# A change to a kernel

A Trainium2 kernel in raw Bass. Each change is traced through the code before it is run; then its result is given, and at the end why.

## The inputs

From the reference program:

~~~python
kernel_name = 'mk_gnn_preln_d4_gnn_r64_570b59'
~~~

The reference program's inputs, by name, type and shape:

~~~text
x: float32 [100000, 64]
src: int32 [25000]
dst: int32 [25000]
edge_attr_32: float32 [25000, 32]
L0_gnn_W_msg_w: float32 [64, 160]
L0_gnn_W_msg_b: float32 [64]
L0_gnn_W_w: float32 [128, 160]
L0_gnn_W_b: float32 [128]
L0_gnn_a: float32 [128, 1]
L1_gnn_fc_w: float32 [64, 64]
L1_gnn_fc_b: float32 [64]
L2_gnn_W1: float32 [64, 64]
L2_gnn_b1: float32 [64]
L2_gnn_W2: float32 [64, 64]
L2_gnn_b2: float32 [64]
L3_gnn_W1: float32 [64, 64]
L3_gnn_b1: float32 [64]
L3_gnn_W2: float32 [64, 64]
L3_gnn_b2: float32 [64]
~~~

## The kernel

This version passes the check below. Parts that the changes do not touch are left out, as marked.

~~~python
from contextlib import ExitStack
import concourse.bass as bass
from concourse import mybir
from concourse.alu_op_type import AluOpType as ALU
F32 = mybir.dt.float32
F16 = mybir.dt.float16
I32 = mybir.dt.int32
U8 = mybir.dt.uint8
ACT = mybir.ActivationFunctionType
AX = mybir.AxisListType
P = 128
N = 100000
E = 25000
F = 64
EF = 32
HQ = 98
TILES = 2 * HQ
HE = HQ * P
EPAD = TILES * P
COLS = TILES * F
ROWS = HE // 256
KP = 64 + ROWS
GP = 4
GROUPS = -(-HQ // GP)
W = GP * P
GT = 4
UR = 1024
NODE_UNITS = -(-N // UR)
HI = 128
LO = 784
HALF = LO // 2
EPS = 1e-5
FAR = 1e30
NOWHERE = float(1 << 20)
BEYOND = 32768.0
LEAD = 12
SHARED = 8
XRING = 4
EARLY = 24
LOCALS = GROUPS
UNITS = LOCALS + NODE_UNITS
LOOK_FRONT = 8
LOOK_SOFT = 14
LOOK_PACE = 8
STAGES = "ABCDEF"
NORMS = "ABD"
TICKS = UNITS + 7
SHARE = dict(A=1.0, B=0.72, C=1.0, D=0.72, E=1.0, F=1.05)
GAP = dict(A=2, B=2, C=2, D=2, E=2, F=0)
QUIET = dict(A=3, B=3, C=3, D=3, E=3, F=4)
def node_ticks(order):
    table, due, done = [], 0.0, 0
    for st, g in order:
        if g == GROUPS - 1:
            due += GAP[st]
        elif g < GROUPS - QUIET[st]:
            due += SHARE[st]
        upto = TICKS if (st, g) == ("F", GROUPS - 5) else min(int(due), TICKS)
        table.append(range(done, upto))
        done = upto
    return table
ORDER = [(st, g) for st in STAGES for g in range(GROUPS)]
TICKS_OF = node_ticks(ORDER)
AHEAD = [t for (st, g), ticks in zip(ORDER, TICKS_OF) for t in ticks if st in "BD" and LOCALS <= t < UNITS]
AHEAD = AHEAD[:len(AHEAD) // 2 * 2]
def own_norm(t):
    return LOCALS <= t < UNITS and t not in AHEAD
def norms_until(t):
    return sum(own_norm(u) for u in range(t))
def pairs_of(g):
    return min(GP, HQ - g * GP)
def need(eng, sem, value, cap=None):
    if isinstance(value, int):
        if value <= 0:
            return
        if cap is not None:
            value = min(value, cap)
    eng.wait_ge(sem, value)
def sems(nc, ctx, prefix, names):
    def made(name, keys):
        return {k: one(f"{prefix}_{name}{k}", ctx, nc) for k in keys}
    out = {}
    for name, _, ring in (n.partition(":") for n in names.split()):
        if ring == "n":
            out[name] = made(name, (1, 2, 3))
        elif ring:
            out[name] = made(name, range(int(ring)))
        else:
            out[name] = one(f"{prefix}_{name}", ctx, nc)
    return out
def one(name, ctx, nc):
    sem = nc.alloc_semaphore(name)
    ctx.phase_sems.append(sem)
    return sem
class Phase:
    def __init__(self, nc):
        self.nc, self.buffers, self.phase_sems = nc, ExitStack(), []
    def enter_context(self, buffer):
        return self.buffers.enter_context(buffer)
    def __enter__(self):
        return self
    def __exit__(self, kind, error, trace):
        if kind is None:
            self.nc.clear_and_free_semaphores(self.phase_sems)
            self.nc.all_engine_barrier()
        self.buffers.close()
def build(nc, A, out):
    with ExitStack() as top:
        def sb(name, shape, dt=F32, ctx=top):
            return ctx.enter_context(nc.sbuf_tensor(name, shape, dt))
        def dram(name, shape, dt=F32):
            return nc.dram_tensor(name, shape, dt).ap()
        bank = [top.enter_context(nc.psum_tensor(f"bank{i}", [P, 512], F32)) for i in range(8)]
        C = dict(
            ident=sb("ident", [P, P]), center=sb("center", [P, P]), mean=sb("mean", [P, P]),
            eps=sb("eps", [P, 1]), wconv=sb("wconv", [P, 4, P]), bias=sb("bias", [P, 4]),
            fc=sb("fc", [P, P]), brow=sb("brow", [2, P]), halves=sb("halves", [2, P]),
            src=sb("src_i", [P, TILES], I32), scat=sb("scat_i", [P, TILES], I32), addr=sb("addr_i", [P, TILES], I32),
# ... lines 119 to 123 left out
        D = dict(
# ... lines 125 to 128 left out
            rows=[dram(f"slot_rows{i}", (P, COLS)) for i in range(5)],
            res=[dram(f"res{i}", (P, COLS)) for i in range(4)], h3=dram("h3_rows", (P, COLS)))
        K = dict(nc=nc, A=A, out=out, bank=bank, C=C, D=D, sb=sb)
        with ExitStack() as early:
# ... lines 133 to 144 left out
def blocks(tile_, rows_):
    return [tile_[h * rows_:h * rows_ + rows_, h * F:h * F + F] for h in range(2)]
def by_tile(a, h):
    return a.rearrange("p (c j h) -> p j h c", j=2, h=2)[:, :, h, :]
def index_phase(K, outer):
    nc, A, C, D, bank = K["nc"], K["A"], K["C"], K["D"], K["bank"]
    H = dict(
# ... lines 152 to 159 left out
    with Phase(nc) as ctx:
        def sb(name, shape, dt=F32):
            return ctx.enter_context(nc.sbuf_tensor(name, shape, dt))
# ... lines 163 to 189 left out
        with nc.Block() as block:
            NE = 4 + 4 + 1
            NW = 8 + 8 + 2 + 2 + 12 + 2 + 2
# ... lines 193 to 195 left out
                def link(ins):
                    n[0] += 1
                    ins.then_inc(s["v"], 1)
                    v.wait_ge(s["v"], n[0])
# ... lines 200 to 232 left out
                def columns(i):
                    got = bank[2 + i][:, 0:256].rearrange("p (j h c) -> p j h c", j=2, h=2)
                    link(v.tensor_copy(by_tile(tf[:, i, :], 0), got[:, :, 0, 0:ROWS]))
                    link(v.tensor_copy(by_tile(tf[:, i, :], 1), got[:, :, 1, 0:ROWS]))
# ... lines 237 to 328 left out
            def _(sp):
                def load(dst_ap, src_ap, sem=s["weights"]):
                    sp.dma_start(dst_ap, src_ap).then_inc(sem, 16)
                def rows_of(a, lo, hi):
                    return a[lo:hi].rearrange("(p c) -> p c", c=256)
                def row_of(a, lo, hi):
                    return a[lo:hi].rearrange("(p c) -> p c", p=1)
# ... lines 336 to 359 left out
                for i, name in enumerate(bc):
                    for h in range(2):
                        if i < 4:
                            load(C["bias"][h * F:h * F + F, i:i + 1], A[name].rearrange("(f o) -> f o", o=1))
                        else:
                            load(C["brow"][h:h + 1, h * F:h * F + F], A[name].rearrange("(o f) -> o f", o=1))
# ... lines 366 to 390 left out
                def columns(i, a):
                    for j in range(2):
                        last = pe.transpose(bank[2 + i][:, 128 * j:128 * j + KP], a[0:KP, 128 * j:128 * j + P], unit)
                    return last
# ... lines 395 to 429 left out
            def _(act):
                act.wait_ge(s["v"], mark["count"])
                act.activation(inv2[0:KP, :], inv2[0:KP, :], ACT.Sqrt).then_inc(s["act"], 1)
                act.wait_ge(s["v"], mark["degree"])
                act.activation(root[:, :, :], root[:, :, :], ACT.Sqrt).then_inc(s["act"], 1)
    return H
def limit(eng, name, rows_):
    reg = eng.alloc_register(name)
    eng.reg_mov(reg, rows_ - 1)
    return reg
def gather_tile(eng, dest, table, bound, index):
    return eng.indirect_dma_start(out=dest, out_offset=None, in_=table,
                                  in_offset=bass.IndirectOffsetOnAxis(ap=index, axis=0),
                                  bounds_check=bound, oob_is_err=False)
def fetch_node_rows(eng, A, C, H, bound, i):
    g = i // (4 * GP)
    k, w, m = g % XRING, pairs_of(g) * P, 2 * pairs_of(g)
    target, j = divmod(i - 4 * GP * g, m)
    t = 2 * GP * g + j
    index, sem = (C["dst"], H["landed"]["xd_in"][k]) if target else (C["src"], H["landed"]["xs_in"][k])
    gather_tile(eng, H["xin"][:, k, target * w + j * F:target * w + j * F + F], A["x"], bound, index[:, t:t + 1]) \
        .then_inc(sem, 16)
def front_phase(K, H):
    nc, A, C, D, bank = K["nc"], K["A"], K["C"], K["D"], K["bank"]
    n, un = GROUPS, len(AHEAD) // 2
    R, RH, XR = 4, 16, XRING
    with Phase(nc) as ctx:
        ctx.phase_sems.extend(H["held"])
        def sb(name, shape, dt=F32):
            return ctx.enter_context(nc.sbuf_tensor(f"fr_{name}", shape, dt))
# ... lines 460 to 467 left out
        h1T, hdT, eT = sb("h1T", [P, W]), sb("hdT", [P, W]), sb("eT", [F, W])
        x2 = sb("x2", [P, 2, W])
        xu, ucent, usq = sb("xu", [P, 3, 2 * W]), sb("ucent", [P, 2 * W]), sb("usq", [P, 2 * W])
        uvar, ulnv, urstd = (sb(a, [P, 16]) for a in ("uvar", "ulnv", "urstd"))
        mean, factor, umean, ufactor = (bank[5][:, 16 * i:16 * i + 16] for i in range(4))
        edge, logit = sb("edge", [P, 2, W // 2]), sb("logit", [2, 2, W])
        s = sems(nc, ctx, "fr", "zeroed hot far hot_d counted tabled logged rooted stored looked kx2:2 kxd:4 kh:2 x2 edges:2 "
                 "mean cent squared var lnv rstd factor hh h1_t hd_t e_t h1T hdT e0T e1T msg logits msg_out logit_out klog:2 "
                 "u_in:3 u_kept:3 umean ucent usq uvar ulnv urstd ufactor uh u_x2")
        s.update(H["landed"])
        def w_of(g):
            return pairs_of(g) * P
        def tiles(g):
            return 2 * pairs_of(g)
        def rows3(a, g):
            return a[:, 0:2 * w_of(g)].rearrange("p (t f) -> p t f", f=F)
        def of_group(a, g):
            return a[:, g * W:g * W + w_of(g)]
        def wide(col, g):
            t = 2 * tiles(g)
            return col[:, 0:t].rearrange("p (t o) -> p t o", o=1).broadcast_to([P, t, F])
        def landed(g):
            return 16 * sum(tiles(j) for j in range(g + 1) if j % XR == g % XR)
        def unit_rows(a):
            return a.rearrange("p (t f) -> p t f", f=F)
        def unit_wide(col):
            return col[:, :].rearrange("p (t o) -> p t o", o=1).broadcast_to([P, 16, F])
        def counts(g):
            first = LEAD + g * SHARED
            return range(first, min(first + SHARED // 2, TILES)), range(first + SHARED // 2, min(first + SHARED, TILES))
        last_count = -(-(TILES - LEAD) // SHARED) - 1
        with nc.Block() as block:
            @block.sync
            def _(sp):
# ... lines 502 to 519 left out
                def load_units(g):
                    if g >= 3:
                        sp.wait_ge(s["u_kept"][g % 3], g // 3 * 16)
                    for j in range(2):
                        first = min((AHEAD[2 * g + j] - LOCALS) * UR, N - UR)
                        sp.dma_start(unit_rows(xu[:, g % 3, j * W:j * W + W]),
                                     A["x"][first:first + UR, :].rearrange("(p r) f -> p r f", r=UR // P)) \
                            .then_inc(s["u_in"][g % 3], 16)
                def keep_units(g):
                    sp.wait_ge(s["u_x2"], g + 1)
                    sp.dma_start(D["nx"][:, 2 * g * W:2 * g * W + 2 * W], xu[:, g % 3, :]).then_inc(s["u_kept"][g % 3], 16)
                def keep_rows(g):
                    k, w = g % XR, w_of(g)
                    sp.wait_ge(s["xd_in"][k], landed(g))
                    sp.dma_start(of_group(D["res"][0], g), xin[:, k, w:2 * w]).then_inc(s["kxd"][k], 16)
                def keep_h(g):
                    sp.wait_ge(s["hh"], g + 1)
                    sp.dma_start(of_group(D["local"][0], g), hh[:, g % 2, 0:w_of(g)]).then_inc(s["kh"][g % 2], 16)
                    sp.wait_ge(s["x2"], g + 1)
                    sp.dma_start(of_group(D["lx"], g), x2[:, g % 2, 0:w_of(g)]).then_inc(s["kx2"][g % 2], 16)
                def keep_logits(g):
                    sp.wait_ge(s["logit_out"], g + 1)
                    m = w_of(g) // 256
                    for h in range(2):
                        sp.dma_start(C["k_logit"][64 * h + 2 * g:64 * h + 2 * g + m, :],
                                     logit[h:h + 1, g % 2, 0:w_of(g)].rearrange("o (c k) -> o c k", k=256)) \
                            .then_inc(s["klog"][g % 2], 16)
# ... lines 547 to 578 left out
            def _(gp):
                bound, bound_t = limit(gp, "x_limit", N), limit(gp, "table_limit", HI * LO)
                for i in range(EARLY, 2 * TILES):
                    g = i // (4 * GP)
                    if i % (4 * GP) == 0 and g >= XR:
                        gp.wait_ge(s["x2"], g - XR + 1)
                        gp.wait_ge(s["kxd"][g % XR], g // XR * 16)
                    fetch_node_rows(gp, A, C, H, bound, i)
# ... lines 587 to 620 left out
                def turn_targets(g):
                    k, w = g % 2, w_of(g)
                    pe.wait_ge(s["h1T"], g + 1)
                    for j in range(pairs_of(g)):
                        last = pe.transpose(bank[4][:, j * P:j * P + P], hh[:, k, w + j * P:w + j * P + P],
                                            C["ident"][:, :])
                    last.then_inc(s["hd_t"], 1)
# ... lines 628 to 659 left out
            def _(act):
                act.preload_act_table_set("natural_log_exp_and_others")
                def hot_d(t):
                    k, c = t % RH, slice(t, t + 1)
                    if t >= 2:
                        act.wait_ge(s["hot_d"], 2 * t - 2)
                    act.activation(d_far[:, t % 2, :], H["io"][:, 0:HI], ACT.Square, bias=H["dhi"][:, c]) \
                        .then_inc(s["far"], 1)
                    act.wait_ge(s["far"], t + 1)
                    if t >= RH:
                        act.wait_ge(s["counted"], t - RH + 1)
                    for a, weight in ((d_h1, H["w1"]), (d_h2, H["w2"])):
                        act.activation(a[:, k, :], d_far[:, t % 2, :], ACT.Relu, bias=weight[:, c], scale=-BEYOND) \
                            .then_inc(s["hot_d"], 1)
                def copies(g):
                    w = w_of(g)
                    act.wait_ge(s["e_t"], g + 1)
                    if g > 0:
                        act.wait_ge(s["msg"], g)
                    act.activation(eT[0:EF, 0:w], bank[6][0:EF, 0:w], ACT.Copy).then_inc(s["e0T"], 1)
                    act.wait_ge(s["h1_t"], g + 1)
                    act.activation(h1T[:, 0:w], bank[4][:, 0:w], ACT.Copy).then_inc(s["h1T"], 1)
                    act.wait_ge(s["hd_t"], g + 1)
                    act.activation(hdT[:, 0:w], bank[4][:, 0:w], ACT.Copy).then_inc(s["hdT"], 1)
                def deviations(g):
                    t, w = 2 * tiles(g), 2 * w_of(g)
                    act.wait_ge(s["cent"], g + 1)
                    act.activation(square[:, 0:w], cent[:, 0:w], ACT.Square).then_inc(s["squared"], 1)
                    if g < un:
                        unit_squares(g)
                    act.wait_ge(s["var"], g + 1)
                    act.activation(lnv[:, 0:t], var[:, 0:t], ACT.Ln, bias=C["eps"][:, 0:1], scale=1.0 / F) \
                        .then_inc(s["lnv"], 1)
                    act.wait_ge(s["lnv"], g + 1)
                    act.activation(rstd[:, 0:t], lnv[:, 0:t], ACT.Exp, scale=-0.5).then_inc(s["rstd"], 1)
                def unit_squares(g):
                    act.wait_ge(s["ucent"], g + 1)
                    act.activation(usq[:, :], ucent[:, :], ACT.Square).then_inc(s["usq"], 1)
                def unit_deviations(g):
                    act.wait_ge(s["uvar"], g + 1)
                    act.activation(ulnv[:, :], uvar[:, :], ACT.Ln, bias=C["eps"][:, 0:1], scale=1.0 / F) \
                        .then_inc(s["ulnv"], 1)
                    act.wait_ge(s["ulnv"], g + 1)
                    act.activation(urstd[:, :], ulnv[:, :], ACT.Exp, scale=-0.5).then_inc(s["urstd"], 1)
                def outputs(g):
                    k, w = g % 2, w_of(g)
                    act.wait_ge(s["logits"], g + 1)
                    if g >= 2:
                        act.wait_ge(s["klog"][k], g // 2 * 32)
                    act.activation(logit[:, k, 0:w], bank[6][0:2, 0:w], ACT.Identity, bias=C["c0"][0:2, 0:1]) \
                        .then_inc(s["logit_out"], 1)
                    act.wait_ge(s["msg"], g + 1)
                    act.activation(of_group(C["keep"], g), bank[7][:, 0:w], ACT.Identity, bias=C["bmsg"][:, 0:1]) \
                        .then_inc(s["msg_out"], 1)
                for t in range(LEAD + SHARED // 2):
# ... lines 715 to 734 left out
            def _(v):
                def hot(t):
                    k = t % R
                    if t >= R:
                        v.wait_ge(s["counted"], t - R + 1)
                    c = slice(t, t + 1)
                    v.tensor_scalar(s_hi[:, k, :], H["io"][:, 0:HI], H["shi"][:, c], None, ALU.is_equal)
                    v.tensor_scalar(s_lo[:, k, :], H["io"][:, :], H["slo"][:, c], None, ALU.is_equal)
                    v.tensor_scalar(d_lo[:, k, :], H["io"][:, :], H["dlo"][:, c], None, ALU.is_equal) \
                        .then_inc(s["hot"], 1)
                def center(g):
                    x = xin[:, g % XR, :]
                    v.wait_ge(s["xs_in"][g % XR], landed(g))
                    v.wait_ge(s["xd_in"][g % XR], landed(g))
                    v.tensor_reduce(mean[:, 0:2 * tiles(g)], rows3(x, g), AX.X, ALU.add).then_inc(s["mean"], 1)
                    v.wait_ge(s["mean"], g + 1)
                    v.scalar_tensor_tensor(rows3(cent, g), wide(mean, g), -1.0 / F, rows3(x, g), ALU.mult, ALU.add) \
                        .then_inc(s["cent"], 1)
                def edge_half(g):
                    w = w_of(g)
                    v.wait_ge(s["e_t"], g + 1)
                    if g > 0:
                        v.wait_ge(s["msg"], g)
                    v.tensor_copy(eT[EF:F, 0:w], bank[6][EF:F, 0:w][:, ::-1]).then_inc(s["e1T"], 1)
                def variance(g):
                    v.wait_ge(s["squared"], g + 1)
                    v.tensor_reduce(var[:, 0:2 * tiles(g)], rows3(square, g), AX.X, ALU.add).then_inc(s["var"], 1)
                def normalise(g):
                    k = g % 2
                    v.wait_ge(s["rstd"], g + 1)
                    if g >= 2:
                        v.wait_ge(s["h1_t"], g - 1)
                        v.wait_ge(s["hd_t"], g - 1)
                        v.wait_ge(s["kh"][k], g // 2 * 16)
                    v.tensor_copy(factor[:, 0:2 * tiles(g)], rstd[:, 0:2 * tiles(g)]).then_inc(s["factor"], 1)
                    v.wait_ge(s["factor"], g + 1)
                    v.scalar_tensor_tensor(rows3(hh[:, k, :], g), rows3(cent, g), 0.0, wide(factor, g), ALU.max, ALU.mult) \
                        .then_inc(s["hh"], 1)
                    v.wait_ge(s["hh"], g + 1)
                    if g >= 2:
                        v.wait_ge(s["kx2"][k], g // 2 * 16)
                    v.tensor_tensor(x2[:, k, 0:w_of(g)], xin[:, g % XR, 0:w_of(g)], hh[:, k, 0:w_of(g)], ALU.add) \
                        .then_inc(s["x2"], 1)
                def unit_center(g):
                    x = unit_rows(xu[:, g % 3, :])
                    v.wait_ge(s["u_in"][g % 3], 32 * (g // 3 + 1))
                    v.tensor_reduce(umean[:, :], x, AX.X, ALU.add).then_inc(s["umean"], 1)
                    v.wait_ge(s["umean"], g + 1)
                    v.scalar_tensor_tensor(unit_rows(ucent[:, :]), unit_wide(umean), -1.0 / F, x, ALU.mult, ALU.add) \
                        .then_inc(s["ucent"], 1)
                def unit_variance(g):
                    v.wait_ge(s["usq"], g + 1)
                    v.tensor_reduce(uvar[:, :], unit_rows(usq[:, :]), AX.X, ALU.add).then_inc(s["uvar"], 1)
                def unit_normalise(g):
                    v.wait_ge(s["urstd"], g + 1)
                    c = unit_rows(ucent[:, :])
                    v.tensor_copy(ufactor[:, :], urstd[:, :]).then_inc(s["ufactor"], 1)
                    v.wait_ge(s["ufactor"], g + 1)
                    v.scalar_tensor_tensor(c, c, 0.0, unit_wide(ufactor), ALU.max, ALU.mult).then_inc(s["uh"], 1)
                    v.wait_ge(s["uh"], g + 1)
                    v.tensor_tensor(xu[:, g % 3, :], xu[:, g % 3, :], ucent[:, :], ALU.add).then_inc(s["u_x2"], 1)
# ... lines 796 to 798 left out
                for t in range(n + 1):
# ... lines 800 to 813 left out
                    if t < n:
                        normalise(t)
                    if t < un:
                        unit_variance(t)
# ... lines 818 to 823 left out
def softmax_phase(K):
    nc, C, D, bank = K["nc"], K["C"], K["D"], K["bank"]
    with Phase(nc) as ctx:
        def sb(name, shape, dt=F32):
            return ctx.enter_context(nc.sbuf_tensor(f"sm_{name}", shape, dt))
# ... lines 829 to 841 left out
                def link(ins):
                    n[0] += 1
                    ins.then_inc(s["v"], 1)
                    v.wait_ge(s["v"], n[0])
                def answered():
                    ask[0] += 1
                    v.wait_ge(s["pe"], ask[0])
# ... lines 849 to 904 left out
                def row(name, a, at):
                    pe.wait_ge(s["v"], mark[name])
                    pe.matmul(bank[0][0:1, 0:KP], a[0:KP, at:at + 1], eye, start=True, stop=True).then_inc(s["pe"], 1)
                def column(name, a, at, to):
                    pe.wait_ge(s["v"], mark[name])
                    pe.matmul(bank[to][0:KP, 0:1], a[0:1, at:at + KP], one_, start=True, stop=True) \
                        .then_inc(s["pe"], 1)
# ... lines 912 to 918 left out
            def _(act):
                act.wait_ge(s["v"], mark["shifted"])
                act.activation(weight[0:KP, :], weight[0:KP, :], ACT.Exp).then_inc(s["act"], 1)
            @block.gpsimd
            def _(gp):
                bound_t = limit(gp, "table_limit_s", HI * LO)
                for t in range(LOOK_FRONT, LOOK_FRONT + LOOK_SOFT):
                    gather_tile(gp, C["found"][:, t, :], D["table"], bound_t, C["look"][:, t:t + 1]) \
                        .then_inc(s["looked"], 16)
                gp.wait_ge(s["looked"], 16 * LOOK_SOFT)
            @block.sync
            def _(sp):
                for h in range(2):
                    sp.dma_start(C["same"][F * h:F * h + F, :], D["same"][h:h + 1, :].broadcast_to([F, HE])) \
                        .then_inc(s["stored"], 16)
                sp.wait_ge(s["v"], mark["att"])
                for h in range(2):
                    sp.dma_start(D["att"][h:h + 1, :].rearrange("o (c k) -> (o c) k", k=256),
                                 share[64 * h:64 * h + ROWS, :]).then_inc(s["stored"], 16)
                sp.wait_ge(s["stored"], 64)
LOCAL_ROWS = (1, 3, 2, 4)
class Nodes:
    def __init__(self, K, ctx):
        def sb(name, r, shape=W):
            return ctx.enter_context(K["nc"].sbuf_tensor(f"node_{name}", [P, r, shape], F32))
        self.x_in, self.x2, self.res, self.x3 = sb("x_in", 3), sb("x2", 2), sb("res", 2), sb("x3", 3)
        self.h1, self.cent = sb("h1", 1), sb("cent", 1)
        self.h = {2: sb("h2", 2), 3: sb("h3", 2)}
        self.act = {2: sb("act2", 1), 3: sb("act3", 1)}
        self.y, self.x4, self.rows = sb("y", 1), sb("x4", 2), sb("rows", 4)
        self.square, self.std = sb("square", 3), sb("std", 2)
        self.mean, self.var, self.lnv, self.rstd = (sb(a, 1, 8) for a in ("mean", "var", "lnv", "rstd"))
        self.s = sems(K["nc"], ctx, "node", "loaded:3 turned x2 res x3 y x4 outT out_rows stored:4 centered:n "
                      "squared:n var:n std:n rstd:n h:n conv1:n act:n conv2:n local_t:4 local_rows:4 mean1 cent1 x2_rows")
    def rows_of(self, a, u):
        first = min((u - LOCALS) * UR, N - UR)
        return a[first:first + UR, :].rearrange("(p r) f -> p r f", r=UR // P)
    def loads(self, u):
        return 16 * (u // 3 + 1)
def node_sync(K, nd, sp):
    s, n, D = nd.s, UNITS, K["D"]
    def load(u):
        need(sp, s["turned"], u - 2)
        if u < LOCALS:
            w = pairs_of(u) * P
            sp.dma_start(nd.x_in[:, u % 3, 0:w], D["lx"][:, u * W:u * W + w]).then_inc(s["loaded"][u % 3], 16)
        elif u in AHEAD:
            at = AHEAD.index(u) * W
            sp.dma_start(nd.x_in[:, u % 3, :], D["nx"][:, at:at + W]).then_inc(s["loaded"][u % 3], 16)
        else:
            sp.dma_start(nd.x_in[:, u % 3, :].rearrange("p (r f) -> p r f", f=F), nd.rows_of(K["A"]["x"], u)) \
                .then_inc(s["loaded"][u % 3], 16)
    def keep_local(kind, u):
        w = pairs_of(u) * P
        sp.wait_ge(s["local_rows"][kind], u + 1)
        sp.dma_start(D["local"][LOCAL_ROWS[kind]][:, u * W:u * W + w], nd.rows[:, kind, 0:w]) \
            .then_inc(s["stored"][kind], 16)
    def write(u):
        i = u - LOCALS
        sp.wait_ge(s["out_rows"], i + 1)
        if u == n - 1:
            sp.wait_ge(s["stored"][(i - 1) % 4], 16 * (LOCALS + (i - 1) // 4 + 1))
        sp.dma_start(nd.rows_of(K["out"], u), nd.rows[:, i % 4, :].rearrange("p (r f) -> p r f", f=F)) \
            .then_inc(s["stored"][i % 4], 16)
    def keep(t):
        if 0 <= t - 4 < LOCALS:
            keep_local(0, t - 4)
            keep_local(2, t - 4)
        if 0 <= t - 6 < LOCALS:
            keep_local(1, t - 6)
            keep_local(3, t - 6)
    def tick(t):
        if t + 2 < n:
            load(t + 2)
        if LOCALS <= t - 7 < n:
            write(t - 7)
    return load, keep, tick
def node_tensor(K, nd, pe):
    s, n, C, bank = nd.s, UNITS, K["C"], K["bank"]
    def local(u):
        return 0 <= u < LOCALS
    def node(u):
        return LOCALS <= u < n
    def turn(src, sem):
        for j in range(GT):
            last = pe.transpose(bank[0][:, j * P:j * P + P], src[:, j * P:j * P + P], C["ident"][:, :])
        last.then_inc(sem, 1)
    def center(i, src, ready, u):
        pe.wait_ge(ready, u + 1)
        need(pe, s["h"][i], u)
        pe.matmul(bank[i][:, :], C["center"][:, :], src, start=True, stop=True).then_inc(s["centered"][i], 1)
    def variance(i, u):
        pe.wait_ge(s["squared"][i], u + 1)
        pe.matmul(bank[4][:, :], C["mean"][:, :], nd.square[:, i - 1, :], start=True, stop=True) \
            .then_inc(s["var"][i], 1)
    def conv1(i, u):
        pe.wait_ge(s["h"][i], u + 1)
        pe.matmul(bank[5 if i == 2 else 1][:, :], C["wconv"][:, 2 * i - 4, :], nd.h[i][:, u % 2, :], start=True, stop=True) \
            .then_inc(s["conv1"][i], 1)
    def conv2(i, u):
        pe.wait_ge(s["act"][i], u + 1)
        pe.matmul(bank[5 if i == 2 else 1][:, :], C["wconv"][:, 2 * i - 3, :], nd.act[i][:, 0, :], start=True, stop=True) \
            .then_inc(s["conv2"][i], 1)
    def first(t):
        if 0 <= t - 3 < n:
            need(pe, s["x3"], t - 3)
            conv1(2, t - 3)
        if 0 <= t - 2 < n:
            need(pe, s["std"][3], min(t - 4, n))
            need(pe, s["std"][2], t - 2)
            variance(2, t - 2)
        if local(t - 3):
            if local(t - 6):
                pe.wait_ge(s["local_rows"][3], t - 5)
            elif local(t - 4):
                pe.wait_ge(s["local_rows"][2], t - 3)
            else:
                pe.wait_ge(s["x2"], t - 1)
            turn(nd.h[2][:, (t - 3) % 2, :], s["local_t"][0])
    def second(t):
        if node(t - 6):
            if t - 2 < n:
                pe.wait_ge(s["x2"], t - 1)
            else:
                pe.wait_ge(s["out_rows"], t - 6 - LOCALS)
            pe.wait_ge(s["x4"], t - 5 - LOCALS)
            turn(nd.x4[:, (t - 6) % 2, :], s["outT"])
        if 0 <= t - 5 < n:
            if node(t - 6):
                pe.wait_ge(s["y"], t - 5 - LOCALS)
            need(pe, s["act"][3], t - 5)
            conv1(3, t - 5)
        if 0 <= t - 4 < n:
            need(pe, s["std"][2], min(t - 1, n))
            need(pe, s["std"][3], t - 4)
            variance(3, t - 4)
        if local(t - 5):
            if local(t - 3):
                pe.wait_ge(s["local_rows"][0], t - 2)
            else:
                pe.wait_ge(s["local_rows"][3], t - 5)
            turn(nd.h[3][:, (t - 5) % 2, :], s["local_t"][1])
        if 0 <= t - 3 < n:
            conv2(2, t - 3)
        if 0 <= t - 1 < n:
            u = t - 1
            if node(t - 6):
                pe.wait_ge(s["out_rows"], t - 5 - LOCALS)
            elif local(t - 5):
                pe.wait_ge(s["local_rows"][1], t - 4)
            elif local(t - 3):
                pe.wait_ge(s["local_rows"][0], t - 2)
            elif local(t - 6):
                pe.wait_ge(s["local_rows"][3], t - 5)
            elif t >= 2:
                pe.wait_ge(s["x2"], t - 1)
            if not own_norm(u):
                pe.wait_ge(s["loaded"][u % 3], nd.loads(u))
            else:
                pe.wait_ge(s["x2_rows"], norms_until(u) + 1)
            turn(nd.x_in[:, u % 3, :], s["turned"])
        if node(t - 5):
            conv2(3, t - 5)
    def third(t):
        if 0 <= t - 3 < n:
            center(3, nd.x3[:, (t - 3) % 3, :], s["x3"], t - 3)
        if local(t - 3):
            pe.wait_ge(s["x2"], t)
            turn(nd.act[2][:, 0, :], s["local_t"][2])
        if 0 <= t - 1 < n:
            center(2, nd.x2[:, (t - 1) % 2, :], s["x2"], t - 1)
        if local(t - 5):
            if local(t - 3):
                pe.wait_ge(s["local_rows"][2], t - 2)
            else:
                pe.wait_ge(s["x2"], t)
            pe.wait_ge(s["act"][3], t - 4)
            turn(nd.act[3][:, 0, :], s["local_t"][3])
    return first, second, third
def node_scalar(K, nd, act):
    s, n, C, bank = nd.s, UNITS, K["C"], K["bank"]
    def local(u):
        return 0 <= u < LOCALS
    def log_var(i, u):
        act.wait_ge(s["var"][i], u + 1)
        need(act, s["h"][i], u)
        act.activation(nd.std[:, i - 2, :], bank[4][:, :], ACT.Ln, bias=C["eps"][:, 0:1]) \
            .then_inc(s["std"][i], 1)
    def deviation(i, u):
        act.wait_ge(s["std"][i], u + 1)
        act.activation(nd.std[:, i - 2, :], nd.std[:, i - 2, :], ACT.Exp, scale=-0.5).then_inc(s["rstd"][i], 1)
    def relu(i, u):
        act.wait_ge(s["conv1"][i], u + 1)
        if local(u - 1):
            act.wait_ge(s["local_t"][i], u)
        if u > 0 and i == 2:
            act.wait_ge(s["conv2"][2], u)
        elif u > LOCALS:
            act.wait_ge(s["conv2"][3], u - LOCALS)
        act.activation(nd.act[i][:, 0, :], bank[5 if i == 2 else 1][:, :], ACT.Relu, bias=C["bias"][:, 2 * i - 4:2 * i - 3]) \
            .then_inc(s["act"][i], 1)
    def squares(i, u):
        act.wait_ge(s["centered"][i], u + 1)
        need(act, s["var"][i], u)
        act.activation(nd.square[:, i - 1, :], bank[i][:, :], ACT.Square).then_inc(s["squared"][i], 1)
    def row_squares(u):
        act.wait_ge(s["cent1"], norms_until(u) + 1)
        act.activation(nd.square[:, 0, :], nd.cent[:, 0, :], ACT.Square).then_inc(s["squared"][1], 1)
    def row_deviation(u):
        i = norms_until(u)
        act.wait_ge(s["var"][1], i + 1)
        act.activation(nd.lnv[:, 0, :], nd.var[:, 0, :], ACT.Ln, bias=C["eps"][:, 0:1], scale=1.0 / F) \
            .then_inc(s["std"][1], 1)
        act.wait_ge(s["std"][1], i + 1)
        act.activation(nd.rstd[:, 0, :], nd.lnv[:, 0, :], ACT.Exp, scale=-0.5).then_inc(s["rstd"][1], 1)
    def local_copy(kind, u):
        act.wait_ge(s["local_t"][kind], u + 1)
        need(act, s["stored"][kind], u * 16)
        act.activation(nd.rows[:, kind, :], bank[0][:, :], ACT.Copy).then_inc(s["local_rows"][kind], 1)
    def begin(t):
        if 0 <= t - 3 < n:
            relu(2, t - 3)
        if 0 <= t - 2 < n:
            log_var(2, t - 2)
    def rest(t):
        if local(t - 3):
            local_copy(0, t - 3)
        if 0 <= t - 2 < n:
            deviation(2, t - 2)
        if LOCALS <= t - 6 < n:
            i = t - 6 - LOCALS
            act.wait_ge(s["outT"], i + 1)
            act.wait_ge(s["stored"][i % 4], 16 * (LOCALS + i // 4))
            act.activation(nd.rows[:, i % 4, :], bank[0][:, :], ACT.Copy).then_inc(s["out_rows"], 1)
        if 0 <= t - 5 < n:
            relu(3, t - 5)
        if 0 <= t - 4 < n:
            log_var(3, t - 4)
        if local(t - 5):
            local_copy(1, t - 5)
        if 0 <= t - 4 < n:
            deviation(3, t - 4)
        if own_norm(t):
            row_squares(t)
        if 0 <= t - 1 < n:
            u = t - 1
            act.wait_ge(s["turned"], u + 1)
            need(act, s["centered"][2], u - 1)
            need(act, s["res"], u - 1)
            act.activation(nd.x2[:, u % 2, :], bank[0][:, :], ACT.Copy).then_inc(s["x2"], 1)
        if 0 <= t - 3 < n:
            squares(3, t - 3)
        if own_norm(t):
            row_deviation(t)
        if local(t - 3):
            local_copy(2, t - 3)
        if 0 <= t - 1 < n:
            squares(2, t - 1)
        if local(t - 5):
            local_copy(3, t - 5)
    return begin, rest
def node_vector(K, nd, v):
    s, n, C, bank = nd.s, UNITS, K["C"], K["bank"]
    def rows3(a):
        return a.rearrange("p (t f) -> p t f", f=F)
    def wide(col):
        return col[:, 0, :].rearrange("p (t o) -> p t o", o=1).broadcast_to([P, 8, F])
    def normalise(i, u):
        v.wait_ge(s["rstd"][i], u + 1)
        h = nd.h[i][:, u % 2, :]
        need(v, s["conv1"][i], u - 1)
        if 0 <= u - 2 < LOCALS:
            v.wait_ge(s["local_t"][i - 2], u - 1)
        v.scalar_tensor_tensor(h, bank[i][:, :], 0.0, nd.std[:, i - 2, :], ALU.max, ALU.mult).then_inc(s["h"][i], 1)
        return h
    def head(t):
        if own_norm(t):
            i, x = norms_until(t), rows3(nd.x_in[:, t % 3, :])
            v.wait_ge(s["loaded"][t % 3], nd.loads(t))
            v.tensor_reduce(nd.mean[:, 0, :], x, AX.X, ALU.add).then_inc(s["mean1"], 1)
            v.wait_ge(s["mean1"], i + 1)
            v.scalar_tensor_tensor(rows3(nd.cent[:, 0, :]), wide(nd.mean), -1.0 / F, x, ALU.mult, ALU.add) \
                .then_inc(s["cent1"], 1)
    def tail(t):
        if 0 <= t - 2 < n:
            u = t - 2
            h = normalise(2, u)
            v.wait_ge(s["h"][2], u + 1)
            v.wait_ge(s["x2"], u + 1)
            v.tensor_tensor(nd.res[:, u % 2, :], nd.x2[:, u % 2, :], h, ALU.add).then_inc(s["res"], 1)
        if 0 <= t - 3 < n:
            u = t - 3
            v.wait_ge(s["conv2"][2], u + 1)
            v.wait_ge(s["res"], u + 1)
            need(v, s["centered"][3], u - 2)
            v.scalar_tensor_tensor(nd.x3[:, u % 3, :], bank[5][:, :], C["bias"][:, 1:2], nd.res[:, u % 2, :],
                                   ALU.add, ALU.add).then_inc(s["x3"], 1)
        if 0 <= t - 4 < n:
            normalise(3, t - 4)
        if own_norm(t):
            v.wait_ge(s["squared"][1], norms_until(t) + 1)
            v.tensor_reduce(nd.var[:, 0, :], rows3(nd.square[:, 0, :]), AX.X, ALU.add).then_inc(s["var"][1], 1)
        if LOCALS <= t - 5 < n:
            u, i = t - 5, t - 5 - LOCALS
            v.wait_ge(s["conv2"][3], i + 1)
            v.wait_ge(s["h"][3], u + 1)
            v.scalar_tensor_tensor(nd.y[:, 0, :], bank[1][:, :], C["bias"][:, 3:4], nd.h[3][:, u % 2, :],
                                   ALU.add, ALU.add).then_inc(s["y"], 1)
            v.wait_ge(s["y"], i + 1)
            v.wait_ge(s["x3"], u + 1)
            need(v, s["outT"], i - 1)
            v.scalar_tensor_tensor(nd.x4[:, u % 2, :], nd.y[:, 0, :], 0.0, nd.x3[:, u % 3, :],
                                   ALU.max, ALU.add).then_inc(s["x4"], 1)
        if own_norm(t):
            i = norms_until(t)
            v.wait_ge(s["rstd"][1], i + 1)
            v.scalar_tensor_tensor(rows3(nd.h1[:, 0, :]), rows3(nd.cent[:, 0, :]), 0.0, wide(nd.rstd),
                                   ALU.max, ALU.mult).then_inc(s["h"][1], 1)
            v.wait_ge(s["h"][1], i + 1)
            v.tensor_tensor(nd.x_in[:, t % 3, :], nd.x_in[:, t % 3, :], nd.h1[:, 0, :], ALU.add) \
                .then_inc(s["x2_rows"], 1)
    return head, tail
def main_phase(K):
    nc, A, C, D, bank = K["nc"], K["A"], K["C"], K["D"], K["bank"]
    R = 4
    with Phase(nc) as ctx:
        def sb(name, r, shape=W):
            return ctx.enter_context(nc.sbuf_tensor(f"mn_{name}", [P, r, shape], F32))
        nd = Nodes(K, ctx)
        ring, aux, rin = sb("ring", R), sb("aux", 2), sb("rin", 3)
        scaled, fcol = sb("scaled", 1), sb("fcol", 2)
        kv = ctx.enter_context(nc.sbuf_tensor("mn_kv", [2, 2, W], F32))
        total, h = sb("total", 2), sb("h", 2)
        mixed, cent, part, square, x = sb("mixed", 1), sb("cent", 2), sb("part", 1), sb("square", 1), sb("x", 3)
        mean, var, lnv, rstd = (sb(a, r, 8) for a, r in (("mean", 1), ("var", 1), ("lnv", 1), ("rstd", 2)))
        tmp = sb("tmp", 1, 2)
        pad, scales, sums = sb("pad", 2, P), sb("scales", 1, 256), sb("sums", 1, 256)
        val, none, partn, hi = (sb(a, 1, TILES) for a in ("val", "none", "partn", "hi"))
        vi = ctx.enter_context(nc.sbuf_tensor("mn_vi", [P, TILES], I32))
        wi = ctx.enter_context(nc.sbuf_tensor("mn_wi", [P, TILES], I32))
        carry = ctx.enter_context(nc.sbuf_tensor("mn_carry", [1, P], F32))
        final = ctx.enter_context(nc.sbuf_tensor("mn_final", [1, P], F32))
        unit = ctx.enter_context(nc.sbuf_tensor("mn_unit", [1, 1], F32))
        keep = C["keep"]
        s = sems(nc, ctx, "mn", "filled:4 kv_in:2 aux_in:2 res_in:3 x_kept:3 fetched:4 gs turned total joined fcol_in:2 scaled product "
                 "mixed back part x mean cent squared var lnv rstd h row res stored h_kept:2 sent looked late late_pe so_kept")
        def w_of(g):
            return pairs_of(g) * P
        def tiles(g):
            return 2 * pairs_of(g)
        def rows3(a, g):
            return a[:, 0:w_of(g)].rearrange("p (t f) -> p t f", f=F)
        def of_group(a, g):
            return a[:, g * W:g * W + w_of(g)]
        def group3(a, g):
            return of_group(a, g).rearrange("p (t f) -> p t f", f=F)
        def wide(col, g, at=0):
            return col[:, at:at + tiles(g)].rearrange("p (t o) -> p t o", o=1).broadcast_to([P, tiles(g), F])
        def scale(col, g):
            return wide(col, g, 2 * GP * g)
        def flat(a):
            return a.rearrange("p (t f) -> (p t) f", f=F)
        n = GROUPS
        order, ticks = ORDER, TICKS_OF
        late_looks = TILES - LOOK_FRONT - LOOK_SOFT
        mark = {}
        def at(st, g):
            return STAGES.index(st) * n + g
        def norm_at(st, g):
            return NORMS.index(st) * n + g
        def x_at(st, g):
            return "ABDF".index(st) * n + g
        def evicted(eng, st, g):
            if st in "CE":
                eng.wait_ge(s["row"], at(st, g) - n + 1)
            elif st == "B":
                eng.wait_ge(s["part"], g + 1)
            else:
                eng.wait_ge(s["x"], x_at(st, g) + 1)
        def turn(i, first):
            return (i - first) // R + 1
        def gathers(i):
            return 16 * sum(tiles(j % n) for j in range(n, i + 1) if j % R == i % R)
        def fcol_uses(i):
            return sum(1 for j in range(i + 1) if j % 2 == i % 2 and order[j][0] != "B")
        def h_uses(i, k):
            return sum(1 for j in range(i) if j % 2 == k and order[j][0] in "AD")
        with nc.Block() as block:
            @block.vector
            def _(v):
# ... lines 1309 to 1354 left out
                def center(st, g, xin):
                    i = norm_at(st, g)
                    v.tensor_reduce(mean[:, 0, 0:tiles(g)], xin, AX.X, ALU.add).then_inc(s["mean"], 1)
                    v.wait_ge(s["mean"], i + 1)
                    v.scalar_tensor_tensor(rows3(cent[:, i % 2, :], g), wide(mean[:, 0, :], g), -1.0 / F, xin,
                                           ALU.mult, ALU.add).then_inc(s["cent"], 1)
# ... lines 1361 to 1400 left out
                def variance(st, g):
                    v.wait_ge(s["squared"], norm_at(st, g) + 1)
                    v.tensor_reduce(var[:, 0, 0:tiles(g)], rows3(square[:, 0, :], g), AX.X, ALU.add) \
                        .then_inc(s["var"], 1)
                def normalise(st, g):
                    i = norm_at(st, g)
                    w = w_of(g)
                    v.wait_ge(s["rstd"], i + 1)
                    if st == "D" or st == "A" and g >= 2:
                        v.wait_ge(s["h_kept"][at(st, g) % 2], 16 * h_uses(at(st, g), at(st, g) % 2))
                    hb = h[:, at(st, g) % 2, :]
                    v.scalar_tensor_tensor(rows3(hb, g), rows3(cent[:, i % 2, :], g), 0.0, wide(rstd[:, i % 2, :], g),
                                           ALU.max, ALU.mult).then_inc(s["h"], 1)
                    v.wait_ge(s["h"], i + 1)
                    if st in "BD":
                        v.tensor_tensor(group3(keep, g), rows3(hb, g), scale(C["f2m"], g), ALU.mult) \
                            .then_inc(s["row"], 1)
                    if st != "D":
                        v.tensor_tensor(x[:, i % 3, 0:w], x[:, i % 3, 0:w], hb[:, 0:w], ALU.add).then_inc(s["res"], 1)
                done, asked = [0], [0]
                def link(ins):
                    done[0] += 1
                    ins.then_inc(s["late"], 1)
                    v.wait_ge(s["late"], done[0])
                def answered():
                    asked[0] += 1
                    v.wait_ge(s["late_pe"], asked[0])
# ... lines 1428 to 1468 left out
                for i, (st, g) in enumerate(order):
# ... lines 1470 to 1481 left out
                    if st in "BD" and g > 0:
                        normalise(st, g - 1)
                    if st == "A" and g > 1:
                        normalise(st, g - 2)
                    if g == n - 1:
                        if st == "A":
                            normalise(st, g - 1)
                        finish(st, g)
                        if st in NORMS:
                            variance(st, g)
                            normalise(st, g)
                        if st == "A":
                            late()
# ... lines 1495 to 1499 left out
            def _(sp):
                def fill(st, g):
# ... lines 1502 to 1510 left out
                    if layer and g == 0:
                        kind = LOCAL_ROWS.index(layer)
                        sp.wait_ge(nd.s["stored"][kind], 16 * LOCALS)
                    sp.dma_start(ring[:, k, 0:w_of(g)], of_group(D["local"][layer], g)).then_inc(s["filled"][k], 16)
                def fill_kv(st, g):
# ... lines 1516 to 1532 left out
                def fill_late(st, g):
# ... lines 1534 to 1536 left out
                    if st in "ABDF":
# ... lines 1538 to 1544 left out
                        if st != "A":
                            last = r - n
                            sp.wait_ge(s["x_kept"][last % 3], 16 * (last // 3 + 1))
                        sp.dma_start(rin[:, r % 3, 0:w_of(g)], of_group(D["res"]["ABDF".index(st)], g)) \
                            .then_inc(s["res_in"][r % 3], 16)
                def store(st, g):
# ... lines 1551 to 1559 left out
                    if st in NORMS:
# ... lines 1561 to 1563 left out
                        else:
                            sp.wait_ge(s["res"], r + 1)
                        sp.dma_start(of_group(D["res"][NORMS.index(st) + 1], g), x[:, r % 3, 0:w_of(g)]) \
                            .then_inc(s["x_kept"][r % 3], 16)
                    if st == "D":
# ... lines 1569 to 1611 left out
            def _(gp):
# ... lines 1613 to 1628 left out
                def send(g):
                    gp.wait_ge(s["row"], at("F", g) - n + 1)
                    for j in range(tiles(g)):
                        t = 2 * GP * g + j
                        gp.indirect_dma_start(
                            out=K["out"], out_offset=bass.IndirectOffsetOnAxis(ap=C["scat"][:, t:t + 1], axis=0),
                            in_=keep[:, t * F:t * F + F], in_offset=None,
                            bounds_check=bound_o, oob_is_err=False).then_inc(s["sent"], 16)
# ... lines 1637 to 1643 left out
                for k in range(4):
                    gp.wait_ge(nd.s["stored"][k], 16 * (LOCALS + (NODE_UNITS - k + 3) // 4))
                for g in range(n):
                    send(g)
                gp.wait_ge(s["sent"], 16 * TILES)
            @block.tensor
            def _(pe):
                weights = dict(B=C["fc"][:, :], C=C["wconv"][:, 0, :], D=C["wconv"][:, 1, :], E=C["wconv"][:, 2, :],
                               F=C["wconv"][:, 3, :])
                first, second, third = node_tensor(K, nd, pe)
                def turn_rows(i, g):
                    pe.wait_ge(s["gs"], i + 1)
                    if i > n:
                        pe.wait_ge(s["mixed"], i - n)
                    for j in range(pairs_of(g)):
                        c = slice(j * P, j * P + P)
                        last = pe.transpose(bank[6][:, c], ring[:, i % R, c], C["ident"][:, :])
                    last.then_inc(s["turned"], 1)
# ... lines 1662 to 1732 left out
            def _(act):
                act.preload_act_table_set("natural_log_exp_and_others")
                begin, rest = node_scalar(K, nd, act)
                def squares(i, g):
                    act.wait_ge(s["cent"], i + 1)
                    act.activation(square[:, 0, 0:w_of(g)], cent[:, i % 2, 0:w_of(g)], ACT.Square) \
                        .then_inc(s["squared"], 1)
                def deviation(i, g):
                    act.wait_ge(s["var"], i + 1)
                    act.activation(lnv[:, 0, 0:tiles(g)], var[:, 0, 0:tiles(g)], ACT.Ln, bias=C["eps"][:, 0:1],
                                   scale=1.0 / F).then_inc(s["lnv"], 1)
                    act.wait_ge(s["lnv"], i + 1)
                    act.activation(rstd[:, i % 2, 0:tiles(g)], lnv[:, 0, 0:tiles(g)], ACT.Exp, scale=-0.5) \
                        .then_inc(s["rstd"], 1)
                def mix(i, st, g):
                    act.wait_ge(s["product"], i - n + 1)
                    w, layer = w_of(g), "CDEF".find(st)
                    if st == "B":
                        act.activation(mixed[:, 0, 0:w], bank[6][:, 0:w], ACT.Copy).then_inc(s["mixed"], 1)
                    else:
                        act.activation(mixed[:, 0, 0:w], bank[6][:, 0:w], ACT.Relu if st in "CE" else ACT.Identity,
                                       bias=C["bias"][:, layer:layer + 1]).then_inc(s["mixed"], 1)
                for i, (st, g) in enumerate(order):
                    if st == "A" and g > 0:
# ... lines 1757 to 1775 left out
_INS = ["x", "src", "dst", "edge_attr_32", "L0_gnn_W_msg_w", "L0_gnn_W_msg_b", "L0_gnn_W_w", "L0_gnn_W_b",
        "L0_gnn_a", "L1_gnn_fc_w", "L1_gnn_fc_b", "L2_gnn_W1", "L2_gnn_b1", "L2_gnn_W2", "L2_gnn_b2",
        "L3_gnn_W1", "L3_gnn_b1", "L3_gnn_W2", "L3_gnn_b2"]
def kernel(**inputs):
# ... lines 1780 to 1785 left out
    for name in _INS:
        a = _np.ascontiguousarray(inputs[name])
        arrays[f"in_{name}_dram"] = a
        args[name] = nc.dram_tensor(f"in_{name}_dram", a.shape, _mybir.dt.from_np(a.dtype),
                                    kind="ExternalInput").ap()
    out = nc.dram_tensor("out_0_dram", (N, F), F32, kind="ExternalOutput").ap()
# ... lines 1792 to 1795 left out
~~~

## The check

Each version is built for the chip and then run in the instruction-level simulator with its race detector on. The run must end, and the outputs must be finite and agree with the reference within bounds. A version can fail by a data race, a semaphore race, a deadlock, NaN or inf, wrong values, a read of memory that it has not written, or a refusal by the build. The simulator fills memory that was never written with NaN and refuses most reads of bytes that still belong to an earlier tile.

## Change 1, to the kernel above

~~~diff
--- before.py
+++ after.py
@@ -1045,7 +1045,7 @@
             turn(nd.x4[:, (t - 6) % 2, :], s["outT"])
         if 0 <= t - 5 < n:
             if node(t - 6):
-                pe.wait_ge(s["y"], t - 5 - LOCALS)
+                pe.wait_ge(s["x4"], t - 5 - LOCALS)
             need(pe, s["act"][3], t - 5)
             conv1(3, t - 5)
         if 0 <= t - 4 < n:
@@ -1201,18 +1201,17 @@
                 .then_inc(s["cent1"], 1)
     def tail(t):
         if 0 <= t - 2 < n:
-            u = t - 2
-            h = normalise(2, u)
-            v.wait_ge(s["h"][2], u + 1)
-            v.wait_ge(s["x2"], u + 1)
-            v.tensor_tensor(nd.res[:, u % 2, :], nd.x2[:, u % 2, :], h, ALU.add).then_inc(s["res"], 1)
+            normalise(2, t - 2)
         if 0 <= t - 3 < n:
             u = t - 3
             v.wait_ge(s["conv2"][2], u + 1)
+            v.wait_ge(s["h"][2], u + 1)
+            v.scalar_tensor_tensor(bank[5][:, :], bank[5][:, :], C["bias"][:, 1:2], nd.h[2][:, u % 2, :],
+                                   ALU.add, ALU.add).then_inc(s["res"], 1)
             v.wait_ge(s["res"], u + 1)
+            v.wait_ge(s["x2"], u + 1)
             need(v, s["centered"][3], u - 2)
-            v.scalar_tensor_tensor(nd.x3[:, u % 3, :], bank[5][:, :], C["bias"][:, 1:2], nd.res[:, u % 2, :],
-                                   ALU.add, ALU.add).then_inc(s["x3"], 1)
+            v.tensor_tensor(nd.x3[:, u % 3, :], bank[5][:, :], nd.x2[:, u % 2, :], ALU.add).then_inc(s["x3"], 1)
         if 0 <= t - 4 < n:
             normalise(3, t - 4)
         if own_norm(t):
@@ -1222,12 +1221,12 @@
             u, i = t - 5, t - 5 - LOCALS
             v.wait_ge(s["conv2"][3], i + 1)
             v.wait_ge(s["h"][3], u + 1)
-            v.scalar_tensor_tensor(nd.y[:, 0, :], bank[1][:, :], C["bias"][:, 3:4], nd.h[3][:, u % 2, :],
+            v.scalar_tensor_tensor(bank[1][:, :], bank[1][:, :], C["bias"][:, 3:4], nd.h[3][:, u % 2, :],
                                    ALU.add, ALU.add).then_inc(s["y"], 1)
             v.wait_ge(s["y"], i + 1)
             v.wait_ge(s["x3"], u + 1)
             need(v, s["outT"], i - 1)
-            v.scalar_tensor_tensor(nd.x4[:, u % 2, :], nd.y[:, 0, :], 0.0, nd.x3[:, u % 3, :],
+            v.scalar_tensor_tensor(nd.x4[:, u % 2, :], bank[1][:, :], 0.0, nd.x3[:, u % 3, :],
                                    ALU.max, ALU.add).then_inc(s["x4"], 1)
         if own_norm(t):
             i = norms_until(t)
~~~

### Trace

1. The diff, hunk by hunk.
- `second`: the wait before `conv1(3, t-5)` moves from `s["y"]` to `s["x4"]` with the same count. It touches bank 1.
- `tail`, t-2 part: `normalise(2, t - 2)` stays. The sum into `nd.res` goes, with its waits `h[2] >= u+1` and `x2 >= u+1`.
- `tail`, t-3 part: bank 5 is rewritten in place as bank5 + bias + `h[2]`, incrementing `res`. Then `x3 = bank5 + nd.x2[u%2]`, incrementing `x3`, with the `x2` wait moved here.
- `tail`, t-5 part: `y` goes in place into bank 1, and `x4` reads bank 1.

2. Bank 1. Is it overwritten before `x4` reads it? `conv1(3, t-5)` writes bank 1. When `node(t-6)` holds, the last vector reader is `x4` of unit t-6, whose index is i = t-6-LOCALS. Its completion makes `x4 = i+1 = t-5-LOCALS`, exactly the new wait. That op is in `tail(t-1)`, while the conv is in `second(t)`. For unit LOCALS+1, the wait is `x4 >= 1`, raised by unit LOCALS. `conv2(3, t-5)` follows in `second(t)` after `relu(3)` has read the bank. `v.wait_ge(s["conv2"][3], i + 1)` precedes the in-place sum, and `y >= i+1` separates the two vector ops. The new wait covers the new last reader.

3. Operand rules. All four ops take one tensor input from PSUM, and the other tensor is in SBUF: `nd.h[...]`, `nd.x2` or `nd.x3`. Output is F32. The Trainium skill's PSUM page allows VectorE one PSUM tensor input and 4-byte writes; the bias column is a pointer scalar. The operands are legal.

4. Bank 5. Does a TensorE write meet the new vector accesses? `conv1(2, t-3)` follows `need(pe, s["x3"], t - 3)`, which covers unit t-4, the last reader through `x3`. ScalarE reads bank 5 in `relu(2, u)` before `act[2]`, which `conv2` awaits. The vector op waits for `conv2[2] >= u+1`. Bank 5 is ordered.

5. `h[2]`. Its reader for unit u is now in `tail(u+3)`. The slot is rewritten by `normalise(2, u+2)` in `tail(u+4)`, later on the same queue, with `v.wait_ge(s["res"], u + 1)` passed in between. In `tail(3)`, `normalise(2, 1)` writes slot 1 while the sum reads slot 0 of unit 0. Order holds.

6. `x2`. It has two slots. Its vector reader used to be the `res` sum; now it is the `x3` op. The writer is ScalarE in `rest(t)`, with u = t-1:
`act.wait_ge(s["turned"], u + 1)`
`need(act, s["centered"][2], u - 1)`
`need(act, s["res"], u - 1)`
and then `act.activation(nd.x2[:, u % 2, :], ...)`.
Is the overwrite held until the new reader is done?
Trip t=3: u=2, slot 0, waits `turned >= 3`, `centered[2] >= 1`, `res >= 1`. Vector `tail(3)` handles unit 0: the bank 5 sum raises `res` to 1, and then the `x3` op reads `nd.x2[:, 0, :]`. So `res = 1` is raised before that read begins.
Trip t=10: the copy of unit 9 writes slot 1 after `res >= 8`. The eighth `res` is unit 7's bank 5 sum; unit 7's `x3` op then reads slot 1.
Near the end, t=n: the copy of unit n-1 waits for `res >= n-2`, whose last increment is unit n-3's. That unit's `x3` op reads the same slot afterwards.
The `res` semaphore no longer guards the last read.

7. Does another wait order the `x3` op of unit t-3 before the copy of unit t-1?
- `turned >= t` comes from `second(t)`. In that function `conv2(2, t-3)` is followed by the x_in turn. The waits between are `out_rows`, `local_rows`, `x2 >= t-1`, `loaded`, or `x2_rows >= norms_until(u)+1`; at t=3 it is `local_rows[0] >= 1`, raised by ScalarE's `local_copy(0, 0)`. None of these needs `x3` of unit t-3. `x2_rows` of unit t-1 comes from `tail(t-1)`, an earlier tick.
- The wait in `first(t)` is `x3 >= t-3`, covering unit t-4 only; at t=3 the value is 0 and `need` emits nothing.
- `x3 >= t-2` is awaited in `third(t)` by `center(3, ...)`, after the turn was issued and signalled.
- `centered[2] >= t-2` is the centring of unit t-3, issued in `third(t-2)`, with no relation to this `x3` op.

8. Could main-phase lines that are left out between the calls supply the order? The `x3` op of unit t-3 needs `conv2(2, t-3)`, issued inside `second(t)`, so TensorE waits before `second(t)` cannot depend on it. From that conv to the `turned` increment all lines are printed. On ScalarE, `tail(t)` first needs `rstd[2] >= t-1` from `deviation(2, t-2)` inside `rest(t)`. From there to the copy every ScalarE wait is printed: `outT`, `stored`, `conv1[3]`, `conv2[3]`, `local_t`, `var[3]`, `h[3] >= t-4`, `std[3]`, `cent1`, and the three in step 6. `h[3] >= t-4` was met in `tail(t-1)`; `cent1` comes from `head(t)`. For node units, `outT` also comes from `second(t)`, before the conv. No unseen line can close this gap.

9. Can the new `res` timing form a cycle? The copy in `rest(t)` waits for a sum in `tail(t)`, which needs `deviation(2, t-2)`, issued earlier in `rest(t)`, and `conv2(2, t-3)`, fed by `relu(2, t-3)` in `begin(t)`. The `x2 >= t-2` wait on the vector side was met in `rest(t-2)`. The old `squares(3, t-3)` in `rest(t)` already depended on `tail(t)` through `centered[3]`. No cycle appears.

10. Weighing. Banks 1 and 5, the operand rules and progress hold. The `x2` slot has a VectorE read and a ScalarE write released by the same `res` increment, with nothing between them, from t=3 onwards. The architecture page of the Trainium skill says that engines run in parallel and are ordered only by semaphores. Wrong values would be a possible consequence, but the unordered pair exists on every schedule. The forecast is a data race on `nd.x2`.

Verdict before the run: it fails with a data race (chance of passing: 3 in 100).

### Result

The version failed with a data race.

~~~text
RaceCondition: Single-core race (core 0)
READ(node_x2) without proper synchronization with prior op WRITE(node_x2) which is Activation instruction #864, but this READ is only synchronized with Activation instructions through #863.
Prior Instruction I-23146 : ACT Activation wait:S[node_res]>=1 out=[dt.float32@node_x2_set:[[1024, 128], [1, 512]]] in=[dt.float32@bank0_set:[[512, 128], [1, 512]], 0, 1, 0] func=ActivationFunctionType.Copy  update:S[node_x2]++1
Current Instruction I-7004 : DVE TensorTensor wait:S[node_x2]>=1 out=[dt.float32@node_x3_set:[[1536, 128], [1, 512]]] in=[dt.float32@bank5_set:[[512, 128], [1, 512]], dt.float32@node_x2_set:[[1024, 128], [1, 512]]] op=AluOpType.add  update:S[node_x3]++1
~~~

## Trying a fix

Step 6's trip t=3 is the message's pair: I-23146 (Activation #864) writes slot 0 after node_res>=1, while I-7004, unit 0's node_x3 add, reads it. The copy must wait for that read, so its node_res wait has to become an x3 wait with the same count.

~~~diff
--- before.py
+++ after.py
@@ -1165,5 +1165,5 @@
             act.wait_ge(s["turned"], u + 1)
             need(act, s["centered"][2], u - 1)
-            need(act, s["res"], u - 1)
+            need(act, s["x3"], u - 1)
             act.activation(nd.x2[:, u % 2, :], bank[0][:, :], ACT.Copy).then_inc(s["x2"], 1)
         if 0 <= t - 3 < n:
~~~

For unit u the copy now waits until unit u-2's x3 add has finished, the last vector read of its slot; centered[2] still covers TensorE. That add, in tail(t), needs conv2(2, t-3) and x2 >= t-2, neither of which depends on this copy, so no cycle appears. The count reaches n-2 at the end. Banks 1 and 5 and h[2] stay ordered; a second hidden race is the small remaining risk. Chance of passing: 93 in 100.

The patched version passed the check.

The run confirms that, with the `x3` wait, the whole change passes in the simulator; the patched version was not run on a chip. The patch cures the fault: the overwrite now waits for the instruction that reads the slot. The order that it newly rules out, the `nd.x2` copy of unit u before unit u-2's `x3` add has finished, is the faulty one, so no sound order is lost to it. All of the change stays.

## Why change 1 failed

The rule comes from the code and the Trainium skill's architecture page: engines run in parallel, only semaphores order them, and unsynced access to the same memory is a real hazard. In the passing kernel the same ScalarE wait was sound, because the instruction incrementing `res` was itself the reader of `nd.x2`. A chip is therefore exposed to wrong sums; whether the timing would produce them was not run.

The trace in hindsight. Step 6 decided it, and steps 7 and 8 rightly excluded the other waits. Step 8 touches left-out lines, but argues from printed ones that they cannot order the pair. The patched version, with only the wait changed, passed; for the simulator that bears out the conclusions of steps 2 to 5 on banks 1 and 5, the PSUM operands and the `h[2]` slots. Step 9 found no cycle with a `res` wait; the patched version waits on the later `x3` of the same `tail(t)`, and its run ended.

To carry over. When a change reorders or fuses operations so that a buffer's read moves to a different instruction, check that the waits before that buffer's overwrite still cover the end of the new last reader, through a semaphore raised by that reader or by an instruction ordered after it, with the count recomputed for the slot.
